# A change to a kernel

A Trainium2 kernel in raw Bass. Each change is traced through the code before it is run; then its result is given, and at the end why.

## The inputs

From the reference program:

~~~python
kernel_name = 'mk_seq_postln_d1_jaxref_r4_0fdc2e'
_drawn_inputs = setup_inputs
def setup_inputs(seed: int=0):
    np.random.seed(seed)
    _w = jnp.asarray
    def _L0_attn_setup():
        import jax, jax.numpy as jnp
        import numpy as np
        LN_EPS = 1e-05
        def _phi(x):
            return jax.nn.elu(x) + 1.0
        key = jax.random.key(seed)
        ks = jax.random.split(key, 5)
        B, N, D = (4, 2048, 256)
        s = 1.0 / np.sqrt(D)
        return {'H': jax.random.normal(ks[0], (B, N, D), dtype=jnp.float32), 'W_qkv': jax.random.normal(ks[1], (3 * D, D), dtype=jnp.float32) * s, 'b_qkv': jax.random.normal(ks[2], (3 * D,), dtype=jnp.float32) * 0.01, 'W_proj': jax.random.normal(ks[3], (D, D), dtype=jnp.float32) * s, 'b_proj': jax.random.normal(ks[4], (D,), dtype=jnp.float32) * 0.01, 'gamma': jnp.ones((D,), dtype=jnp.float32), 'beta': jnp.zeros((D,), dtype=jnp.float32)}
    _L0_attn_in = _L0_attn_setup()
    def _L0_ffn_setup():
        import jax, jax.numpy as jnp
        import numpy as np
        B, S, H = (4, 512, 256)
        E = 8
        GS = 2
        NG = E // GS
        F = int(H * 4 * (2.0 / 3.0))
        key = jax.random.key(seed)
        ks = jax.random.split(key, 7)
        sc_h = 1.0 / np.sqrt(H)
        sc_f = 1.0 / np.sqrt(F)
        return {'x': jax.random.normal(ks[0], (B, S, H), dtype=jnp.float32), 'Wr': jax.random.normal(ks[1], (H, E), dtype=jnp.float32) * sc_h, 'br': jnp.zeros((E,), dtype=jnp.float32), 'W_up': jax.random.normal(ks[2], (NG, H, F), dtype=jnp.float32) * sc_h, 'b_up': jax.random.normal(ks[3], (NG, F), dtype=jnp.float32) * 0.01, 'W_down': jax.random.normal(ks[4], (E, F, H), dtype=jnp.float32) * sc_f, 'b_down': jax.random.normal(ks[5], (E, H), dtype=jnp.float32) * 0.01}
    _L0_ffn_in = _L0_ffn_setup()
    _d = {'L0_attn_H': _L0_attn_in['H'], 'L0_attn_W_qkv': _L0_attn_in['W_qkv'], 'L0_attn_b_qkv': _L0_attn_in['b_qkv'], 'L0_attn_W_proj': _L0_attn_in['W_proj'], 'L0_attn_b_proj': _L0_attn_in['b_proj'], 'L0_attn_gamma': _L0_attn_in['gamma'], 'L0_attn_beta': _L0_attn_in['beta'], 'L0_ffn_Wr': _L0_ffn_in['Wr'], 'L0_ffn_br': _L0_ffn_in['br'], 'L0_ffn_W_up': _L0_ffn_in['W_up'], 'L0_ffn_b_up': _L0_ffn_in['b_up'], 'L0_ffn_W_down': _L0_ffn_in['W_down'], 'L0_ffn_b_down': _L0_ffn_in['b_down']}
    _x0 = _d['L0_attn_H']
    _d['L0_attn_H'] = jax.random.normal(jax.random.fold_in(jax.random.key(seed), 1), (1, 4096, 256), dtype=_x0.dtype)
    del _x0
    return _d
def setup_inputs(seed=0):
    import zlib
    import numpy as np
    out = dict(_drawn_inputs(seed))
    spreads = {'L0_attn_gamma': (1.0, 0.2), 'L0_attn_beta': (0.0, 0.1), 'L0_ffn_br': (0.0, 0.1)}
    factors = {'L0_ffn_b_up': 25.214, 'L0_ffn_b_down': 8.0}
    for name, (base, spread) in spreads.items():
        noise = np.random.default_rng([zlib.crc32(name.encode()), seed]).standard_normal(out[name].shape)
        drawn = base * np.exp(spread * noise) if base else spread * noise
        out[name] = jnp.asarray(drawn.astype(out[name].dtype))
    for name, factor in factors.items():
        out[name] = (out[name] * factor).astype(out[name].dtype)
    return out
~~~

## The kernel

This version passes the check below. Parts that the changes do not touch are left out, as marked.

~~~python
from contextlib import ExitStack
import numpy as np
import concourse.bass as bass
from concourse import mybir
P = 128
ALU = mybir.AluOpType
ACT = mybir.ActivationFunctionType
AX = mybir.AxisListType
F32 = mybir.dt.float32
BF16 = mybir.dt.bfloat16
I32 = mybir.dt.int32
N = 4096
D = 256
C = D // P
HEADS = 16
HD = D // HEADS
HH = HEADS // C
TB = 4
BLK = TB * P
NT = N // P
NB = NT // TB
E = 8
GS = 2
G = E // GS
F = int(D * 4 * (2.0 / 3.0))
FT = -(-F // P)
FR = F - (FT - 1) * P
KSEL = N // E
KT = KSEL // P
EPS = 1e-5
ROW = D + E
HC = D + 2
CH = 2 * P
NCH = N // CH
BITS = 30
RB = 2
ROUNDS = BITS // RB
CAND = (1 << RB) - 1
C_ID, C_HEAD, C_SAME, C_BEFORE, C_IOTA = (P * i for i in range(5))
C_HEAD8 = 5 * P
C_FOUR = C_HEAD8 + HH
C_TILE = C_FOUR + KT
C_PART = C_TILE + NT
C_HALF = C_PART + 1
C_EPS = C_HALF + TB
C_NEG = C_EPS + TB
C_ALL = C_NEG + TB
R_BK, R_BP, R_GAMMA, R_BETA = (D * i for i in range(4))
R_BR = 4 * D
R_ALL = R_BR + E
PER = N // 2 // P
HALF = PER // TB
def constants():
    p = np.arange(P)
    c = np.zeros((P, C_ALL), np.float32)
    c[:, C_ID:C_ID + P] = np.eye(P)
    c[:, C_HEAD:C_HEAD + P] = p[:, None] // HD == p // HD
    c[:, C_SAME:C_SAME + P] = p[:, None] % E == p % E
    c[:, C_BEFORE:C_BEFORE + P] = (p[:, None] % E == p % E) & (p[:, None] < p)
    c[:, C_IOTA:C_IOTA + P] = p
    c[:, C_HEAD8:C_HEAD8 + HH] = p[:, None] // HD == np.arange(HH)
    c[:, C_FOUR:C_FOUR + KT] = np.arange(KT)
    c[:, C_TILE:C_TILE + NT] = np.arange(NT)
    c[:, C_PART] = p
    c[:, C_HALF:C_HALF + TB] = -0.5
    c[:, C_EPS:C_EPS + TB] = EPS
    c[:, C_NEG:C_NEG + TB] = -1.0
    steps = [j << (BITS - RB * (r + 1)) for r in range(ROUNDS) for j in range(1, CAND + 1)]
    return c, np.tile(np.array(steps, np.int32), (P, 1))
def build(nc, x, xt, xtq, wqkv, bq, bv, wp, rows, wr, wup, bup, wdn, cst, steps, out):
    with ExitStack() as ctx:
        def sb(name, shape, dt=F32):
            return ctx.enter_context(nc.sbuf_tensor(name, shape, dt))
        def sem(name):
            return ctx.enter_context(nc.semaphore(name))
        table = nc.dram_tensor("table", [N, ROW], F32, kind="Internal").ap()
        ysum = nc.dram_tensor("ysum", [N, D], F32, kind="Internal").ap()
        ps = ctx.enter_context(nc.psum_tensor("ps", [P, 8, 512], F32))
        cs = sb("cs", [P, C_ALL])
        stp = sb("stp", [P, ROUNDS * CAND], I32)
        rw = sb("rw", [P, R_ALL])
        wqkv_s = sb("wqkv_s", [P, C, 3 * D])
        wp_s = sb("wp_s", [P, C, D])
        wr_s = sb("wr_s", [P, C, E])
# ... lines 85 to 87 left out
        h_all = sb("h_all", [P, NT, HC])
        ht_all = sb("ht_all", [P, C, N])
# ... lines 90 to 101 left out
        den = sb("den", [P, TB, HEADS])
        rden = sb("rden", [P, TB, HEADS])
        att = sb("att", [P, TB, D])
        att_t = sb("att_t", [P, TB, C, P])
        zb = sb("zb", [P, TB, D])
        zn = sb("zn", [P, 2, D])
        st = sb("st", [P, 2, 6])
        mv = sb("mv", [P, TB, 2])
        mv2 = sb("mv2", [P, TB, 2])
        ve = sb("ve", [P, TB])
        ve2 = sb("ve2", [P, TB])
        rstd = sb("rstd", [P, TB])
        rstd2 = sb("rstd2", [P, TB])
        xx = sb("xx", [P, 2, D])
        xb = sb("xb", [P, TB, D])
        us = sb("us", [P, TB, D])
        x1 = sb("x1", [P, TB, D])
        x1t = sb("x1t", [P, TB, C, P])
        lg = sb("lg", [P, NT, E])
        mx = sb("mx", [P, NT])
        sm = sb("sm", [P, NT])
# ... lines 123 to 160 left out
        s_keyw = sem("s_keyw")
        s_wts = sem("s_wts")
        s_ring = [sem(f"s_ring{i}") for i in range(2)]
        s_h = [sem(f"s_h{i}") for i in range(2)]
        s_ht = [sem(f"s_ht{i}") for i in range(2)]
        s_ones = sem("s_ones")
        s_kmm = sem("s_kmm")
        s_kx = sem("s_kx")
# ... lines 169 to 171 left out
        s_khmm = sem("s_khmm")
# ... lines 173 to 177 left out
        s_qmm = sem("s_qmm")
        s_qact = sem("s_qact")
        s_qread = sem("s_qread")
        s_q = sem("s_q")
        s_amm = sem("s_amm")
        s_den = sem("s_den")
        s_att = sem("s_att")
        s_attin = [sem(f"s_attin{i}") for i in range(2)]
        s_attmm = sem("s_attmm")
        s_attt = sem("s_attt")
        s_zmm = sem("s_zmm")
        s_zb = sem("s_zb")
        s_st = sem("s_st")
        s_st2 = sem("s_st2")
        s_mv = sem("s_mv")
        s_ve = sem("s_ve")
        s_rs = sem("s_rs")
        s_xx = sem("s_xx")
        s_xb = sem("s_xb")
        s_zn = sem("s_zn")
        s_us = sem("s_us")
        s_mv2 = sem("s_mv2")
        s_ve2 = sem("s_ve2")
        s_rs2 = sem("s_rs2")
        s_x1 = sem("s_x1")
        s_x1out = sem("s_x1out")
        s_x1free = sem("s_x1free")
        s_x1mm = sem("s_x1mm")
        s_x1t = sem("s_x1t")
        s_lmm = sem("s_lmm")
        s_lg = sem("s_lg")
        s_soft = sem("s_soft")
# ... lines 210 to 249 left out
        ident = cs[:, C_ID:C_ID + P]
# ... lines 251 to 255 left out
        xtq_t = xtq.rearrange("(c p) n -> p c n", p=P)
        block = ctx.enter_context(nc.Block())
        def pair_steps(eng, step):
            for j in range(4):
                step(0, j, "first")
            with eng.Fori(1, NB // 2 - 1) as i:
                for j in range(4):
                    step(i, j, "loop")
            for j in range(4):
                step(NB // 2 - 1, j, "last")
            for j in range(2):
                step(NB // 2, j, "drain")
        def tile_steps(eng, step):
            for kind, begin, end in (("attend", 0, HALF), ("begin", HALF, HALF + 1), ("both", HALF + 1, NB - 1),
                                     ("attended", NB - 1, NB), ("rows", NB, NB + HALF - 1),
                                     ("last", NB + HALF - 1, NB + HALF), ("drain", NB + HALF, NB + HALF + 1)):
                if end - begin == 1:
                    for t in range(TB):
                        step(begin, t, kind)
                else:
                    with eng.Fori(begin, end) as n:
                        for t in range(TB):
                            step(n, t, kind)
        def attends(kind):
            return kind in ("attend", "begin", "both", "attended")
        def prefetches(kind):
            return kind in ("attend", "begin", "both")
        def has_row(kind, t, lag):
            return {"attend": False, "begin": t >= lag, "drain": t < lag}.get(kind, True)
        def stand(eng, semaphore, value):
            eng.wait_ge(semaphore, value)
            eng.sem_inc(s_stood, 1)
        def has(kind, t, lag):
            return {"first": t >= lag, "drain": t < lag}.get(kind, True)
        @block.sync
        def _(sp):
            sp.dma_start(wqkv_s[:, :, D:2 * D], wqkv.rearrange("(c p) e -> p c e", p=P)[:, :, D:2 * D]).then_inc(s_keyw, 16)
            sp.dma_start(rw[:], rows).then_inc(s_keyw, 16)
            def load_block(i, half):
                b = 2 * i + half
                cols = bass.ds(b * BLK, BLK)
                sp.dma_start(ht_ring[:, half], xt_t[:, :, cols]).then_inc(s_ring[half], 16)
                sp.dma_start(h_all[:, bass.ds(b * TB, TB), 0:D], x_t[:, bass.ds(b * TB, TB), :]).then_inc(s_h[half], 16)
            load_block(0, 0)
            load_block(0, 1)
            sp.dma_start(cs[:], cst).then_inc(s_wts, 16)
            sp.dma_start(stp[:], steps).then_inc(s_wts, 16)
            for half in (0, 1):
                sp.dma_start(wqkv_s[:, :, 2 * D * half:2 * D * half + D],
                             wqkv.rearrange("(c p) e -> p c e", p=P)[:, :, 2 * D * half:2 * D * half + D]).then_inc(s_wts, 16)
            sp.dma_start(wp_s[:], wp.rearrange("(c p) e -> p c e", p=P)).then_inc(s_wts, 16)
            sp.dma_start(wr_s[:], wr.rearrange("(c p) e -> p c e", p=P)).then_inc(s_wts, 16)
            sp.dma_start(bq_s[:], bq).then_inc(s_wts, 16)
            sp.dma_start(bv_s[:], bv).then_inc(s_wts, 16)
            sp.dma_start(bup_s[:], bup).then_inc(s_wts, 16)
            with sp.Fori(1, NB // 2) as i:
                for half in range(2):
                    stand(sp, s_kmm, 4 * i + (2 * half - 2))
                    stand(sp, s_h[half], 16 * i)
                    load_block(i, half)
            with sp.Fori(0, NB // 2) as i:
                for half in range(2):
                    cols = bass.ds((2 * i + half) * BLK, BLK)
                    sp.dma_start(ht_all[:, :, cols], xtq_t[:, :, cols]).then_inc(s_ht[half], 16)
                    stand(sp, s_ht[half], 16 * i + 16)
            def load_up(g):
                sp.dma_start(wup_s[:], wup[bass.ds(g, 1)].rearrange("g (c p) f -> p (g c) f", p=P)).then_inc(s_wup, 16)
            def load_down(e):
                full = (FT - 1) * P
                sp.dma_start(wdn_s[:, 0:FT - 1, :],
                             wdn[bass.ds(e, 1), 0:full, :].rearrange("g (f p) d -> p (g f) d", p=P)).then_inc(s_wdn, 16)
                sp.dma_start(wdn_s[0:FR + 1, FT - 1:FT, :],
                             wdn[bass.ds(e, 1), full:F + 1, :].rearrange("g p d -> p g d")).then_inc(s_wdn, 16)
            load_up(0)
            load_down(0)
            def store_tile(n, t):
                stand(sp, s_x1, TB * n + (t + 1))
                tile = TB * n + t
                sp.dma_start(table_t[:, bass.ds(tile, 1), 0:D], x1[:, t:t + 1, :]).then_inc(s_x1out, 16)
                sp.dma_start(ysum_t[:, bass.ds(tile, 1), :], x1[:, t:t + 1, :]).then_inc(s_x1out, 16)
                stand(sp, s_x1out, 32 * TB * n + 32 * (t + 1))
                sp.sem_inc(s_x1free, 1)
# ... lines 338 to 367 left out
        def _(pe):
            def keys(i, j, kind):
# ... lines 370 to 380 left out
                if has(kind, j, 2):
                    back = j - 2
                    pe.wait_ge(s_key, 4 * i + (back + 1))
                    if j % 2 == 0:
                        if j == 0:
                            pe.wait_ge(s_h[1], 16 * i)
                        else:
                            pe.wait_ge(s_h[0], 16 * i + 16)
                    for u in range(2):
                        for c in range(C):
                            begins = kind == "first" and back == 0 and u == 0
                            ends_ = kind == "drain" and j == 1 and u == 1
                            mm = pe.matmul(ps[:, 2 + c, 0:HC], key[:, back % 4, u, c * P:(c + 1) * P],
                                           h_all[:, bass.ds(i * 8 + (2 * back + u), 1), :].rearrange("p a h -> p (a h)"),
                                           start=begins, stop=ends_, skip_group_check=True)
                    mm.then_inc(s_khmm, 1)
            pe.wait_ge(s_keyw, 32)
            pe.wait_ge(s_ones, 1)
            pair_steps(pe, keys)
            pe.wait_ge(s_wts, 16 * 9)
            pe.wait_ge(s_kh, 2)
            for c in range(C):
                for h in range(C):
                    pe.transpose(ps[:, 4, h * D + c * P:h * D + (c + 1) * P], kh[:, c, h * P:(h + 1) * P], ident)
# ... lines 405 to 412 left out
                              start=(h == 0), stop=False)
                mm = pe.matmul(ps[:, 6, half], k1row[:, half], bv_s[:, half], start=False, stop=True)
            mm.then_inc(s_kvmm, 1)
            pe.wait_ge(s_ht[0], 16 * (NB // 2))
            pe.wait_ge(s_ht[1], 16 * (NB // 2))
            def queries(n, m):
                for c in range(C):
                    mm = pe.matmul(ps[:, m, :], wqkv_s[:, c, m * P:(m + 1) * P], ht_all[:, c, bass.ds(n * BLK, BLK)],
                                   start=(c == 0), stop=(c == C - 1))
                mm.then_inc(s_qmm, 1)
            def tokens(n, t, kind):
                row = TB * (n - HALF) + t
                if attends(kind):
                    if t == 0:
                        pe.wait_ge(s_q, C * n + C)
                    pe.wait_ge(s_att, TB * n + (t + 1))
                    for c in range(C):
                        mm = pe.matmul(ps[:, 2 + t % 2, c * (P + HH):(c + 1) * (P + HH)], qt[:, c, t * P:(t + 1) * P],
                                       kvk[:, c, :], start=True, stop=True)
                    mm.then_inc(s_amm, 1)
                if has_row(kind, t, 1):
                    pe.wait_ge(s_attt, row)
                    pe.wait_ge(s_zb, row)
                    for c in range(C):
                        mm = pe.matmul(ps[:, 5 + (t - 1) % 2, 0:D], att_t[:, (t - 1) % TB, c, :], wp_s[:, c, :],
                                       start=(c == 0), stop=(c == C - 1))
                    mm.then_inc(s_zmm, 1)
                if has_row(kind, t, 4):
                    pe.wait_ge(s_x1t, row - 3)
                    for c in range(C):
                        mm = pe.matmul(ps[:, 7, D:D + E], x1t[:, t, c, :], wr_s[:, c, :], start=(c == 0), stop=(c == C - 1))
                    mm.then_inc(s_lmm, 1)
                if prefetches(kind) and t < C:
                    pe.wait_ge(s_qread, C * n + (t + 1))
                    queries(n + 1, t)
                if has_row(kind, t, 0):
                    pe.wait_ge(s_attin[t % 2], 32 * (n - HALF) + 16 * (t // 2 + 1))
                    for c in range(C):
                        mm = pe.transpose(ps[:, 4, c * P:(c + 1) * P], att[:, t, c * P:(c + 1) * P], ident)
                    mm.then_inc(s_attmm, 1)
                if has_row(kind, t, 3):
                    pe.wait_ge(s_x1, row - 2)
                    if has_row(kind, t, 4):
                        pe.wait_ge(s_lg, row - 3)
                    for c in range(C):
                        mm = pe.transpose(ps[:, 7, c * P:(c + 1) * P], x1[:, (t - 3) % TB, c * P:(c + 1) * P], ident)
                    mm.then_inc(s_x1mm, 1)
            for m in range(C):
                queries(0, m)
            pe.wait_ge(s_kv, 1)
            tile_steps(pe, tokens)
            pe.wait_ge(s_prob, 1)
            for h in range(2):
                mm = pe.transpose(ps[:, 0, h * P:(h + 1) * P], prob[:, h * NCH:(h + 1) * NCH, :].rearrange("p i e -> p (i e)"), ident)
            mm.then_inc(s_svmm, 1)
            with pe.Fori(0, ROUNDS) as r:
                pe.wait_ge(s_cnt, r + 1)
                pe.matmul(ps[:, 1, 0:CAND], cs[:, C_SAME:C_SAME + P], cnt[:], start=True, stop=True).then_inc(s_tot, 1)
            pe.wait_ge(s_sel, 1)
            pe.matmul(ps[:, 1, 0:1], cs[:, C_SAME:C_SAME + P], ends[:, 0:1], start=True, stop=True)
            pe.matmul(ps[:, 1, 1:2], cs[:, C_BEFORE:C_BEFORE + P], scan[:, CH - 1:CH], start=True, stop=True).then_inc(s_tot, 1)
            pe.wait_ge(s_sel, 2)
            pe.matmul(ps[:, 1, 0:1], cs[:, C_BEFORE:C_BEFORE + P], place[:, CH - 1:CH], start=True, stop=True).then_inc(s_tot, 1)
# ... lines 476 to 479 left out
            def lists(e):
                pe.wait_ge(s_hot, e + 1)
                for s in range(NT):
                    mm = pe.matmul(ps[:, 6, 0:2 * KT], hot[:, s, :], pay[:, s].rearrange("p w k -> p (w k)"),
                                   start=(s == 0), stop=(s == NT - 1))
                mm.then_inc(s_idmm, 1)
            def turn(e):
                pe.wait_ge(s_gat, 16 * KT * e + 16 * KT)
                for c in range(C):
                    for k in range(KT):
                        mm = pe.transpose(ps[:, 2 + c, k * P:(k + 1) * P], xg[:, k, c * P:(c + 1) * P], ident)
                mm.then_inc(s_xtmm, 1)
# ... lines 492 to 526 left out
        def _(dve):
            dve.memset(h_all[:, :, D:HC], 1.0).then_inc(s_ones, 1)
            dve.sem_inc(s_kx, 2)
            def keys(i, j, kind):
                if has(kind, j, 0):
# ... lines 532 to 534 left out
                    dve.tensor_tensor(kx[:, j % 2, :].rearrange("p (u d) -> p u d", u=2),
                                      ps[:, j % 2, :].rearrange("p (u d) -> p u d", u=2),
                                      rw[:, R_BK:R_BK + D].unsqueeze(1).to_broadcast([P, 2, D]), ALU.add).then_inc(s_kx, 1)
                if has(kind, j, 1):
                    dve.wait_ge(s_kexp, 4 * i + j)
                    b = (j - 1) % 2
                    dve.scalar_tensor_tensor(out=key[:, (j - 1) % 4].rearrange("p u d -> p (u d)"), in0=kx[:, b, :], scalar=0.0,
                                             in1=kexp[:, b, :], op0=ALU.max, op1=ALU.add).then_inc(s_key, 1)
            dve.wait_ge(s_keyw, 32)
            pair_steps(dve, keys)
            dve.wait_ge(s_khmm, NT // 2)
            for c in range(C):
                dve.tensor_copy(kh[:, c, :], ps[:, 2 + c, 0:HC]).then_inc(s_kh, 1)
# ... lines 548 to 554 left out
            dve.wait_ge(s_kvmm, 1)
            dve.tensor_tensor(kvk[:, :, 0:P], ps[:, 6, 0:D].rearrange("p (c v) -> p c v", c=C),
                              cs[:, C_HEAD:C_HEAD + P].unsqueeze(1).to_broadcast([P, C, P]), ALU.mult).then_inc(s_kv, 1)
            def make_q(n):
                for m in range(C):
                    dve.wait_ge(s_qread, C * n + (m + 1))
                    dve.scalar_tensor_tensor(out=qt[:, m, :], in0=qexp[:, m, :], scalar=1.0, in1=qrel[:, m, :],
                                             op0=ALU.min, op1=ALU.add).then_inc(s_q, 1)
            def tokens(n, t, kind):
                tile = TB * (n - HALF) + t
                if has_row(kind, t, 2):
                    u = (t - 2) % TB
                    dve.wait_ge(s_rs, tile - 1)
                    dve.tensor_scalar(zn[:, 0, :], zb[:, u, :], mv[:, u, 0:1], rstd[:, u:u + 1],
                                      ALU.subtract, ALU.mult).then_inc(s_zn, 1)
                    dve.wait_ge(s_zn, 2 * tile - 3)
                    dve.tensor_tensor(zn[:, 1, :], zn[:, 0, :], rw[:, R_GAMMA:R_GAMMA + D], ALU.mult).then_inc(s_zn, 1)
                    dve.wait_ge(s_zn, 2 * tile - 2)
                    dve.wait_ge(s_xb, tile - 1)
                    dve.tensor_tensor(us[:, u, :], zn[:, 1, :], xb[:, u, :], ALU.add).then_inc(s_us, 1)
                    dve.wait_ge(s_us, tile - 1)
                    dve.bn_stats(st[:, 1, :], us[:, u, :]).then_inc(s_st2, 1)
                if attends(kind):
                    dve.wait_ge(s_amm, TB * n + (t + 1))
                    bank = ps[:, 2 + t % 2, 0:C * (P + HH)].rearrange("p (c w) -> p c w", c=C)
                    dve.tensor_scalar(den[:, t].rearrange("p (c h) -> p c h", c=C), bank[:, :, P:P + HH], 1e-6, None,
                                      ALU.max).then_inc(s_den, 1)
                    dve.wait_ge(s_den, 2 * TB * n + (2 * t + 1))
                    dve.reciprocal(rden[:, t, :], den[:, t, :]).then_inc(s_den, 1)
                if has_row(kind, t, 2):
                    stand(dve, s_st2, tile - 1)
                    dve.bn_aggr(mv2[:, (t - 2) % TB, :], st[:, 1, :]).then_inc(s_mv2, 1)
                if attends(kind):
                    w = 0 if kind == "attend" else 1
                    j = bass.ds(TB * (n - HALF * w) + t, 1)
                    dve.wait_ge(s_den, 2 * TB * n + (2 * t + 2))
                    dve.tensor_tensor(heads[:, PER * w:PER * (w + 1), :].rearrange("p (c h) (j d) -> p c h j d", c=C, j=PER)[:, :, :, j, :].rearrange("p c h j d -> p c h (j d)"),
                                      bank[:, :, 0:P].rearrange("p c (h d) -> p c h d", h=HH),
                                      rden[:, t, :].rearrange("p (c h) -> p c h", c=C).unsqueeze(3).to_broadcast([P, C, HH, HD]),
                                      ALU.mult).then_inc(s_att, 1)
                if prefetches(kind) and t == TB - 1:
                    make_q(n + 1)
                if has_row(kind, t, 3):
                    u = (t - 3) % TB
                    dve.wait_ge(s_rs2, tile - 2)
                    dve.wait_ge(s_x1free, tile - 2)
                    dve.tensor_scalar(x1[:, u, :], us[:, u, :], mv2[:, u, 0:1], rstd2[:, u:u + 1],
                                      ALU.subtract, ALU.mult).then_inc(s_x1, 1)
                if has_row(kind, t, 4):
                    dve.wait_ge(s_lmm, tile - 3)
                    dve.tensor_tensor(lg[:, bass.ds(tile - 4, 1), :].rearrange("p a e -> p (a e)"), ps[:, 7, D:D + E],
                                      rw[:, R_BR:R_BR + E], ALU.add).then_inc(s_lg, 1)
                if has_row(kind, t, 1):
                    u = (t - 1) % TB
                    dve.wait_ge(s_zmm, tile)
                    dve.tensor_tensor(zb[:, u, :], ps[:, 5 + u % 2, 0:D], rw[:, R_BP:R_BP + D], ALU.add).then_inc(s_zb, 1)
                    dve.wait_ge(s_zb, tile + 2)
                    dve.bn_stats(st[:, 0, :], zb[:, u, :]).then_inc(s_st, 1)
                    stand(dve, s_st, tile)
                    dve.bn_aggr(mv[:, u, :], st[:, 0, :]).then_inc(s_mv, 1)
            dve.sem_inc(s_att, 2)
            dve.sem_inc(s_zb, 2)
            make_q(0)
            tile_steps(dve, tokens)
            wide = [P, NT, E]
            dve.wait_ge(s_lg, NT)
            dve.tensor_reduce(mx[:], lg[:], AX.X, ALU.max).then_inc(s_soft, 1)
            dve.wait_ge(s_soft, 1)
            dve.tensor_tensor(prob[:], lg[:], mx[:].unsqueeze(2).to_broadcast(wide), ALU.subtract).then_inc(s_soft, 1)
            dve.wait_ge(s_exp, 1)
            dve.tensor_reduce(sm[:], lg[:], AX.X, ALU.add).then_inc(s_soft, 1)
            dve.wait_ge(s_soft, 3)
            dve.reciprocal(mx[:], sm[:]).then_inc(s_soft, 1)
            dve.wait_ge(s_soft, 4)
            dve.tensor_tensor(prob[:], lg[:], mx[:].unsqueeze(2).to_broadcast(wide), ALU.mult).then_inc(s_prob, 1)
            dve.memset(thr[:], 0.0).then_inc(s_thr, 1)
            dve.memset(mid[0:64, FT - 1, :], 1.0).then_inc(s_midone, 1)
# ... lines 632 to 689 left out
            def numbers(e, k):
                dve.wait_ge(s_idmm, e + 1)
                dve.tensor_copy(idp[:], ps[:, 6, 0:2 * KT]).then_inc(s_idp, 1)
                dve.wait_ge(s_idp, e + 1)
                dve.scalar_tensor_tensor(out=idx[:, k, :], in0=idp[:, 0:KT], scalar=float(P), in1=idp[:, KT:2 * KT],
                                         op0=ALU.mult, op1=ALU.add).then_inc(s_idx, 1)
            def gates(e, k):
                dve.wait_ge(s_gat, 16 * KT * e + 16 * KT)
                dve.tensor_copy(gate[:, k, :].unsqueeze(2), xg[:, :, bass.ds(D + e, 1)]).then_inc(s_gate, 1)
# ... lines 699 to 720 left out
            def last_norm(i, half):
                b = 2 * i + half
                dve.wait_ge(s_yin[half], 16 * i + 16)
                dve.wait_ge(s_fnm, 2 * b + 2)
                for t in range(TB):
                    dve.bn_stats(fst[:, t % 2, :], h_all[:, bass.ds(b * TB + t, 1), 0:D].rearrange("p a d -> p (a d)")).then_inc(s_fst, 1)
                    stand(dve, s_fst, TB * b + (t + 1))
                    dve.bn_aggr(fmv[:, half, t, :], fst[:, t % 2, :]).then_inc(s_fmv, 1)
# ... lines 729 to 732 left out
        def _(act):
            def keys(i, j, kind):
# ... lines 735 to 740 left out
                act.wait_ge(s_kneg, 4 * i + (j + 1))
                act.activation(kexp[:, j % 2, :], kneg[:, j % 2, :], ACT.Exp, scale=-1.0).then_inc(s_kexp, 1)
            pair_steps(act, keys)
            def queries(n, m):
                act.wait_ge(s_qmm, C * n + (m + 1))
                act.activation(qrel[:, m, :], ps[:, m, :], ACT.Relu, bias=bq_s[:, m:m + 1])
                act.activation(qexp[:, m, :], ps[:, m, :], ACT.Exp, bias=bq_s[:, m:m + 1]).then_inc(s_qread, 1)
            def regroup(row, t):
                act.dma_start(att[:, t % TB:t % TB + 1, :], heads[:, bass.ds(row, 1), :]).then_inc(s_attin[t % 2], 16)
            def tokens(n, t, kind):
                tile = TB * (n - HALF) + t
                if prefetches(kind) and t < C:
                    act.wait_ge(s_q, C * n + (t + 1))
                    queries(n + 1, t)
                if kind == "begin" and t == 0:
                    act.wait_ge(s_att, PER + 2)
                    for row in range(2):
                        regroup(row, row)
                if has_row(kind, t, 0):
                    act.wait_ge(s_attmm, tile + 1)
                    act.copy(att_t[:, t].rearrange("p c k -> p (c k)"), ps[:, 4, 0:D]).then_inc(s_attt, 1)
                if has_row(kind, t, 3):
                    act.wait_ge(s_x1mm, tile - 2)
                    act.copy(x1t[:, (t - 3) % TB].rearrange("p c k -> p (c k)"), ps[:, 7, 0:D]).then_inc(s_x1t, 1)
                if has_row(kind, t, 0) and not (kind == "last" and t >= TB - 2):
                    if kind == "attended" and t == TB - 2:
                        act.wait_ge(s_att, NT + 2)
                    regroup(tile + 2, t + 2)
            act.wait_ge(s_wts, 16 * 9)
            for m in range(C):
                queries(0, m)
            tile_steps(act, tokens)
            act.wait_ge(s_soft, 2)
            act.activation(lg[:], prob[:], ACT.Exp).then_inc(s_exp, 1)
            def turn(e):
                act.wait_ge(s_xtmm, e + 1)
                for c in range(C):
                    act.copy(xgt[:, c, :], ps[:, 2 + c, :]).then_inc(s_xt, 1)
            def expert(g, k, last):
                e = GS * g + k
                for f in range(FT):
# ... lines 782 to 794 left out
            def last_norm(i, half):
                b = 2 * i + half
                stand(act, s_fnm, 2 * b + 6)
                for t in range(TB):
                    row = h_all[:, bass.ds(b * TB + t, 1), 0:D].rearrange("p a d -> p (a d)")
                    act.activation(row, row, ACT.Identity, bias=fnm[:, half, t:t + 1], scale=frs[:, half, t:t + 1]).then_inc(s_fin, 1)
# ... lines 801 to 805 left out
        def _(pool):
            def tokens(n, t, kind):
                tile = TB * (n - HALF) + t
                if has_row(kind, t, 2):
                    u = (t - 2) % TB
                    pool.wait_ge(s_mv2, tile - 1)
                    pool.tensor_tensor(ve2[:, u:u + 1], mv2[:, u, 1:2], cs[:, C_EPS:C_EPS + 1], ALU.add).then_inc(s_ve2, 1)
                    pool.wait_ge(s_ve2, tile - 1)
                    pool.tensor_tensor(rstd2[:, u:u + 1], ve2[:, u:u + 1], cs[:, C_HALF:C_HALF + 1], ALU.pow).then_inc(s_rs2, 1)
                if has_row(kind, t, 1):
                    u = (t - 1) % TB
                    row = h_all[:, bass.ds(tile - 1, 1), 0:D].rearrange("p a d -> p (a d)")
                    pool.tensor_tensor(xx[:, u % 2, :], row, row, ALU.add).then_inc(s_xx, 1)
                    pool.wait_ge(s_xx, tile)
                    pool.tensor_tensor(xb[:, u, :], xx[:, u % 2, :], rw[:, R_BETA:R_BETA + D], ALU.add).then_inc(s_xb, 1)
                    pool.wait_ge(s_mv, tile)
                    pool.tensor_tensor(ve[:, u:u + 1], mv[:, u, 1:2], cs[:, C_EPS:C_EPS + 1], ALU.add).then_inc(s_ve, 1)
                    pool.wait_ge(s_ve, tile)
                    pool.tensor_tensor(rstd[:, u:u + 1], ve[:, u:u + 1], cs[:, C_HALF:C_HALF + 1], ALU.pow).then_inc(s_rs, 1)
            pool.wait_ge(s_keyw, 32)
            pool.wait_ge(s_wts, 16 * 9)
            for half in range(2):
                pool.wait_ge(s_h[half], 16 * (NB // 2))
            tile_steps(pool, tokens)
            pool.wait_ge(s_x1out, 32 * NT)
            pool.wait_ge(s_probout, 16)
            def gather(e, k, slot_used):
                if slot_used:
                    pool.wait_ge(s_xtmm, e)
                    pool.wait_ge(s_gate, e)
                stand(pool, s_idx, e + 1)
                for j in range(KT):
                    pool.indirect_dma_start(out=xg[:, j, :], out_offset=None, in_=table[:, :],
                                            in_offset=bass.IndirectOffsetOnAxis(ap=idx[:, k, j:j + 1], axis=0)).then_inc(s_gat, 16)
# ... lines 840 to 871 left out
def kernel(L0_attn_H, L0_attn_W_qkv, L0_attn_b_qkv, L0_attn_W_proj, L0_attn_b_proj, L0_attn_gamma, L0_attn_beta,
# ... lines 873 to 901 left out
    for name, a in ins.items():
        a = np.ascontiguousarray(a)
        arrays[name] = a
        args.append(nc.dram_tensor(name, a.shape, mybir.dt.from_np(a.dtype), kind="ExternalInput").ap())
    args.append(nc.dram_tensor("out", (N, D), F32, kind="ExternalOutput").ap())
# ... lines 907 to 910 left out
~~~

## The check

Each version is built for the chip and then run in the instruction-level simulator with its race detector on. The run must end, and the outputs must be finite and agree with the reference within bounds. A version can fail by a data race, a semaphore race, a deadlock, NaN or inf, wrong values, a read of memory that it has not written, or a refusal by the build. The simulator fills memory that was never written with NaN and refuses most reads of bytes that still belong to an earlier tile. The race detector takes semaphore waits and drains, with what follows from them, as order. Queue order serves between TensorE's matmuls and transposes, except in the row-tile case below; on another engine it does not order a compute instruction's write after an earlier compute instruction's read, whatever the distance. It also counts as data races, when nothing orders them, two engines on one PSUM bank and 32-partition quadrant, reads included; two matmuls from different row tiles of one tiling mode into one bank and quadrant; and two Pool instructions in which different Q7 cores both read or both write the same 16 partitions, the cores being counted from each operand's start partition. A wait on an engine's compute instruction covers its earlier compute instructions. Most reads of SBUF or PSUM bytes last written under another tensor's name are refused, padding included.

## Change 1, to the kernel above

~~~diff
--- before.py
+++ after.py
@@ -44,11 +44,13 @@
 C_HALF = C_PART + 1
 C_EPS = C_HALF + TB
 C_NEG = C_EPS + TB
-C_ALL = C_NEG + TB
+C_PICK = C_NEG + TB
+C_ALL = C_PICK + P
 R_BK, R_BP, R_GAMMA, R_BETA = (D * i for i in range(4))
 R_BR = 4 * D
 R_ALL = R_BR + E
 PER = N // 2 // P
+PARTS = 3
 HALF = PER // TB
 def constants():
     p = np.arange(P)
@@ -65,6 +67,7 @@
     c[:, C_HALF:C_HALF + TB] = -0.5
     c[:, C_EPS:C_EPS + TB] = EPS
     c[:, C_NEG:C_NEG + TB] = -1.0
+    c[:, C_PICK:C_PICK + P] = ((p % 32 == 0) & (p // 32 < PARTS))[:, None]
     steps = [j << (BITS - RB * (r + 1)) for r in range(ROUNDS) for j in range(1, CAND + 1)]
     return c, np.tile(np.array(steps, np.int32), (P, 1))
 def build(nc, x, xt, xtq, wqkv, bq, bv, wp, rows, wr, wup, bup, wdn, cst, steps, out):
@@ -102,21 +105,22 @@
         den = sb("den", [P, TB, HEADS])
         rden = sb("rden", [P, TB, HEADS])
         att = sb("att", [P, TB, D])
-        att_t = sb("att_t", [P, TB, C, P])
-        zb = sb("zb", [P, TB, D])
-        zn = sb("zn", [P, 2, D])
+        turned = sb("turned", [P, TB, 2 * C, P])
+        zg = sb("zg", [P, TB, D])
         st = sb("st", [P, 2, 6])
         mv = sb("mv", [P, TB, 2])
         mv2 = sb("mv2", [P, TB, 2])
         ve = sb("ve", [P, TB])
         ve2 = sb("ve2", [P, TB])
+        nm = sb("nm", [P, TB])
         rstd = sb("rstd", [P, TB])
         rstd2 = sb("rstd2", [P, TB])
-        xx = sb("xx", [P, 2, D])
-        xb = sb("xb", [P, TB, D])
+        shift2 = sb("shift2", [P, TB])
         us = sb("us", [P, TB, D])
         x1 = sb("x1", [P, TB, D])
-        x1t = sb("x1t", [P, TB, C, P])
+        bp_left = sb("bp_left", [P, D])
+        bp_parts = sb("bp_parts", [PARTS * 32, D], BF16)
+        pick_parts = sb("pick_parts", [PARTS * 32, P], BF16)
         lg = sb("lg", [P, NT, E])
         mx = sb("mx", [P, NT])
         sm = sb("sm", [P, NT])
@@ -162,7 +166,8 @@
         s_wts = sem("s_wts")
         s_ring = [sem(f"s_ring{i}") for i in range(2)]
         s_h = [sem(f"s_h{i}") for i in range(2)]
-        s_ht = [sem(f"s_ht{i}") for i in range(2)]
+        s_ht = sem("s_ht")
+        s_x2b = sem("s_x2b")
         s_ones = sem("s_ones")
         s_kmm = sem("s_kmm")
         s_kx = sem("s_kx")
@@ -183,27 +188,25 @@
         s_den = sem("s_den")
         s_att = sem("s_att")
         s_attin = [sem(f"s_attin{i}") for i in range(2)]
-        s_attmm = sem("s_attmm")
-        s_attt = sem("s_attt")
+        s_parts = sem("s_parts")
+        s_turnmm = sem("s_turnmm")
+        s_turned = sem("s_turned")
         s_zmm = sem("s_zmm")
-        s_zb = sem("s_zb")
         s_st = sem("s_st")
         s_st2 = sem("s_st2")
         s_mv = sem("s_mv")
+        s_zg = sem("s_zg")
         s_ve = sem("s_ve")
         s_rs = sem("s_rs")
-        s_xx = sem("s_xx")
-        s_xb = sem("s_xb")
-        s_zn = sem("s_zn")
         s_us = sem("s_us")
         s_mv2 = sem("s_mv2")
         s_ve2 = sem("s_ve2")
+        s_nm = sem("s_nm")
         s_rs2 = sem("s_rs2")
+        s_shift2 = sem("s_shift2")
         s_x1 = sem("s_x1")
         s_x1out = sem("s_x1out")
         s_x1free = sem("s_x1free")
-        s_x1mm = sem("s_x1mm")
-        s_x1t = sem("s_x1t")
         s_lmm = sem("s_lmm")
         s_lg = sem("s_lg")
         s_soft = sem("s_soft")
@@ -308,16 +311,18 @@
             sp.dma_start(bq_s[:], bq).then_inc(s_wts, 16)
             sp.dma_start(bv_s[:], bv).then_inc(s_wts, 16)
             sp.dma_start(bup_s[:], bup).then_inc(s_wts, 16)
+            def load_queries(b):
+                cols = bass.ds(b * BLK, BLK)
+                sp.dma_start(ht_all[:, :, cols], xtq_t[:, :, cols]).then_inc(s_ht, 16)
             with sp.Fori(1, NB // 2) as i:
                 for half in range(2):
                     stand(sp, s_kmm, 4 * i + (2 * half - 2))
                     stand(sp, s_h[half], 16 * i)
                     load_block(i, half)
-            with sp.Fori(0, NB // 2) as i:
-                for half in range(2):
-                    cols = bass.ds((2 * i + half) * BLK, BLK)
-                    sp.dma_start(ht_all[:, :, cols], xtq_t[:, :, cols]).then_inc(s_ht[half], 16)
-                    stand(sp, s_ht[half], 16 * i + 16)
+            load_queries(0)
+            with sp.Fori(1, NB) as b:
+                stand(sp, s_ht, 16 * b)
+                load_queries(b)
             def load_up(g):
                 sp.dma_start(wup_s[:], wup[bass.ds(g, 1)].rearrange("g (c p) f -> p (g c) f", p=P)).then_inc(s_wup, 16)
             def load_down(e):
@@ -329,7 +334,7 @@
             load_up(0)
             load_down(0)
             def store_tile(n, t):
-                stand(sp, s_x1, TB * n + (t + 1))
+                stand(sp, s_x1, TB * n + (t + 1 + TB))
                 tile = TB * n + t
                 sp.dma_start(table_t[:, bass.ds(tile, 1), 0:D], x1[:, t:t + 1, :]).then_inc(s_x1out, 16)
                 sp.dma_start(ysum_t[:, bass.ds(tile, 1), :], x1[:, t:t + 1, :]).then_inc(s_x1out, 16)
@@ -394,10 +399,19 @@
                                            h_all[:, bass.ds(i * 8 + (2 * back + u), 1), :].rearrange("p a h -> p (a h)"),
                                            start=begins, stop=ends_, skip_group_check=True)
                     mm.then_inc(s_khmm, 1)
+            def queries(n, m):
+                for c in range(C):
+                    mm = pe.matmul(ps[:, m, :], wqkv_s[:, c, m * P:(m + 1) * P], ht_all[:, c, bass.ds(n * BLK, BLK)],
+                                   start=(c == 0), stop=(c == C - 1))
+                mm.then_inc(s_qmm, 1)
             pe.wait_ge(s_keyw, 32)
             pe.wait_ge(s_ones, 1)
             pair_steps(pe, keys)
             pe.wait_ge(s_wts, 16 * 9)
+            pe.wait_ge(s_kx, NT // 2 + 2)
+            pe.wait_ge(s_ht, 16)
+            for m in range(C):
+                queries(0, m)
             pe.wait_ge(s_kh, 2)
             for c in range(C):
                 for h in range(C):
@@ -413,15 +427,31 @@
                               start=(h == 0), stop=False)
                 mm = pe.matmul(ps[:, 6, half], k1row[:, half], bv_s[:, half], start=False, stop=True)
             mm.then_inc(s_kvmm, 1)
-            pe.wait_ge(s_ht[0], 16 * (NB // 2))
-            pe.wait_ge(s_ht[1], 16 * (NB // 2))
-            def queries(n, m):
-                for c in range(C):
-                    mm = pe.matmul(ps[:, m, :], wqkv_s[:, c, m * P:(m + 1) * P], ht_all[:, c, bass.ds(n * BLK, BLK)],
-                                   start=(c == 0), stop=(c == C - 1))
-                mm.then_inc(s_qmm, 1)
             def tokens(n, t, kind):
                 row = TB * (n - HALF) + t
+                if has_row(kind, t, 1):
+                    pe.wait_ge(s_turned, row + 1)
+                    pe.wait_ge(s_zg, row)
+                    bank = ps[:, 5 + (t - 1) % 2, 0:D]
+                    pe.matmul(bank, pick_parts[:], bp_parts[:], start=True, stop=False)
+                    for c in range(C):
+                        mm = pe.matmul(bank, turned[:, (t - 1) % TB, c, :], wp_s[:, c, :], start=False, stop=(c == C - 1))
+                    mm.then_inc(s_zmm, 1)
+                turns = 0
+                if has_row(kind, t, 0) or has_row(kind, t, 3):
+                    pe.wait_ge(s_turned, row + 1)
+                if has_row(kind, t, 0):
+                    pe.wait_ge(s_attin[t % 2], 32 * (n - HALF) + 16 * (t // 2 + 1))
+                    for c in range(C):
+                        mm = pe.transpose(ps[:, 4, c * P:(c + 1) * P], att[:, t, c * P:(c + 1) * P], ident)
+                    turns = 1
+                if has_row(kind, t, 3):
+                    pe.wait_ge(s_x1, row - 2 + TB)
+                    for c in range(C):
+                        mm = pe.transpose(ps[:, 4, D + c * P:D + (c + 1) * P], x1[:, (t - 3) % TB, c * P:(c + 1) * P], ident)
+                    turns = 1
+                if turns:
+                    mm.then_inc(s_turnmm, 1)
                 if attends(kind):
                     if t == 0:
                         pe.wait_ge(s_q, C * n + C)
@@ -430,36 +460,19 @@
                         mm = pe.matmul(ps[:, 2 + t % 2, c * (P + HH):(c + 1) * (P + HH)], qt[:, c, t * P:(t + 1) * P],
                                        kvk[:, c, :], start=True, stop=True)
                     mm.then_inc(s_amm, 1)
-                if has_row(kind, t, 1):
-                    pe.wait_ge(s_attt, row)
-                    pe.wait_ge(s_zb, row)
-                    for c in range(C):
-                        mm = pe.matmul(ps[:, 5 + (t - 1) % 2, 0:D], att_t[:, (t - 1) % TB, c, :], wp_s[:, c, :],
-                                       start=(c == 0), stop=(c == C - 1))
-                    mm.then_inc(s_zmm, 1)
-                if has_row(kind, t, 4):
-                    pe.wait_ge(s_x1t, row - 3)
-                    for c in range(C):
-                        mm = pe.matmul(ps[:, 7, D:D + E], x1t[:, t, c, :], wr_s[:, c, :], start=(c == 0), stop=(c == C - 1))
-                    mm.then_inc(s_lmm, 1)
                 if prefetches(kind) and t < C:
                     pe.wait_ge(s_qread, C * n + (t + 1))
+                    if t == 0:
+                        pe.wait_ge(s_ht, 16 * n + 32)
                     queries(n + 1, t)
-                if has_row(kind, t, 0):
-                    pe.wait_ge(s_attin[t % 2], 32 * (n - HALF) + 16 * (t // 2 + 1))
+                if has_row(kind, t, 3):
+                    pe.wait_ge(s_turned, row + 2)
                     for c in range(C):
-                        mm = pe.transpose(ps[:, 4, c * P:(c + 1) * P], att[:, t, c * P:(c + 1) * P], ident)
-                    mm.then_inc(s_attmm, 1)
-                if has_row(kind, t, 3):
-                    pe.wait_ge(s_x1, row - 2)
-                    if has_row(kind, t, 4):
-                        pe.wait_ge(s_lg, row - 3)
-                    for c in range(C):
-                        mm = pe.transpose(ps[:, 7, c * P:(c + 1) * P], x1[:, (t - 3) % TB, c * P:(c + 1) * P], ident)
-                    mm.then_inc(s_x1mm, 1)
-            for m in range(C):
-                queries(0, m)
+                        mm = pe.matmul(ps[:, 7, bass.ds((row - 3) * E, E)], turned[:, t, C + c, :], wr_s[:, c, :],
+                                       start=(c == 0), stop=(c == C - 1))
+                    mm.then_inc(s_lmm, 1)
             pe.wait_ge(s_kv, 1)
+            pe.wait_ge(s_parts, 8)
             tile_steps(pe, tokens)
             pe.wait_ge(s_prob, 1)
             for h in range(2):
@@ -540,6 +553,14 @@
                     b = (j - 1) % 2
                     dve.scalar_tensor_tensor(out=key[:, (j - 1) % 4].rearrange("p u d -> p (u d)"), in0=kx[:, b, :], scalar=0.0,
                                              in1=kexp[:, b, :], op0=ALU.max, op1=ALU.add).then_inc(s_key, 1)
+                if kind in ("loop", "last"):
+                    double(4 * i + (j - 4))
+            def double(pair):
+                dve.wait_ge(s_khmm, pair + 1)
+                tiles = h_all[:, bass.ds(2 * pair, 2), 0:D]
+                dve.scalar_tensor_tensor(out=tiles, in0=tiles, scalar=2.0,
+                                         in1=rw[:, R_BETA:R_BETA + D].unsqueeze(1).to_broadcast([P, 2, D]),
+                                         op0=ALU.mult, op1=ALU.add).then_inc(s_x2b, 1)
             dve.wait_ge(s_keyw, 32)
             pair_steps(dve, keys)
             dve.wait_ge(s_khmm, NT // 2)
@@ -555,6 +576,21 @@
             dve.wait_ge(s_kvmm, 1)
             dve.tensor_tensor(kvk[:, :, 0:P], ps[:, 6, 0:D].rearrange("p (c v) -> p c v", c=C),
                               cs[:, C_HEAD:C_HEAD + P].unsqueeze(1).to_broadcast([P, C, P]), ALU.mult).then_inc(s_kv, 1)
+            for pair in range(NT // 2 - 4, NT // 2):
+                double(pair)
+            dve.tensor_copy(pick_parts[:], cs[0:PARTS * 32, C_PICK:C_PICK + P]).then_inc(s_parts, 1)
+            dve.tensor_copy(bp_parts[:], rw[0:PARTS * 32, R_BP:R_BP + D]).then_inc(s_parts, 1)
+            done = 2
+            for part in range(1, PARTS):
+                at = slice(32 * part, 32 * part + 32)
+                src = rw[at, R_BP:R_BP + D]
+                for _ in range(part):
+                    dve.wait_ge(s_parts, done)
+                    dve.tensor_tensor(bp_left[at, :], src, bp_parts[at, :], ALU.subtract).then_inc(s_parts, 1)
+                    dve.wait_ge(s_parts, done + 1)
+                    dve.tensor_copy(bp_parts[at, :], bp_left[at, :]).then_inc(s_parts, 1)
+                    src = bp_left[at, :]
+                    done += 2
             def make_q(n):
                 for m in range(C):
                     dve.wait_ge(s_qread, C * n + (m + 1))
@@ -565,13 +601,11 @@
                 if has_row(kind, t, 2):
                     u = (t - 2) % TB
                     dve.wait_ge(s_rs, tile - 1)
-                    dve.tensor_scalar(zn[:, 0, :], zb[:, u, :], mv[:, u, 0:1], rstd[:, u:u + 1],
-                                      ALU.subtract, ALU.mult).then_inc(s_zn, 1)
-                    dve.wait_ge(s_zn, 2 * tile - 3)
-                    dve.tensor_tensor(zn[:, 1, :], zn[:, 0, :], rw[:, R_GAMMA:R_GAMMA + D], ALU.mult).then_inc(s_zn, 1)
-                    dve.wait_ge(s_zn, 2 * tile - 2)
-                    dve.wait_ge(s_xb, tile - 1)
-                    dve.tensor_tensor(us[:, u, :], zn[:, 1, :], xb[:, u, :], ALU.add).then_inc(s_us, 1)
+                    dve.wait_ge(s_zg, tile + 1)
+                    dve.wait_ge(s_x1, tile - 1)
+                    dve.scalar_tensor_tensor(out=us[:, u, :], in0=zg[:, u, :], scalar=rstd[:, u:u + 1],
+                                             in1=h_all[:, bass.ds(tile - 2, 1), 0:D].rearrange("p a d -> p (a d)"),
+                                             op0=ALU.mult, op1=ALU.add).then_inc(s_us, 1)
                     dve.wait_ge(s_us, tile - 1)
                     dve.bn_stats(st[:, 1, :], us[:, u, :]).then_inc(s_st2, 1)
                 if attends(kind):
@@ -594,30 +628,25 @@
                                       ALU.mult).then_inc(s_att, 1)
                 if prefetches(kind) and t == TB - 1:
                     make_q(n + 1)
-                if has_row(kind, t, 3):
-                    u = (t - 3) % TB
-                    dve.wait_ge(s_rs2, tile - 2)
-                    dve.wait_ge(s_x1free, tile - 2)
-                    dve.tensor_scalar(x1[:, u, :], us[:, u, :], mv2[:, u, 0:1], rstd2[:, u:u + 1],
-                                      ALU.subtract, ALU.mult).then_inc(s_x1, 1)
-                if has_row(kind, t, 4):
-                    dve.wait_ge(s_lmm, tile - 3)
-                    dve.tensor_tensor(lg[:, bass.ds(tile - 4, 1), :].rearrange("p a e -> p (a e)"), ps[:, 7, D:D + E],
-                                      rw[:, R_BR:R_BR + E], ALU.add).then_inc(s_lg, 1)
                 if has_row(kind, t, 1):
                     u = (t - 1) % TB
+                    bank = ps[:, 5 + u % 2, 0:D]
                     dve.wait_ge(s_zmm, tile)
-                    dve.tensor_tensor(zb[:, u, :], ps[:, 5 + u % 2, 0:D], rw[:, R_BP:R_BP + D], ALU.add).then_inc(s_zb, 1)
-                    dve.wait_ge(s_zb, tile + 2)
-                    dve.bn_stats(st[:, 0, :], zb[:, u, :]).then_inc(s_st, 1)
+                    dve.bn_stats(st[:, 0, :], bank).then_inc(s_st, 1)
                     stand(dve, s_st, tile)
                     dve.bn_aggr(mv[:, u, :], st[:, 0, :]).then_inc(s_mv, 1)
+                    dve.wait_ge(s_mv, tile)
+                    dve.scalar_tensor_tensor(out=zg[:, u, :], in0=bank, scalar=mv[:, u, 0:1], in1=rw[:, R_GAMMA:R_GAMMA + D],
+                                             op0=ALU.subtract, op1=ALU.mult).then_inc(s_zg, 1)
             dve.sem_inc(s_att, 2)
-            dve.sem_inc(s_zb, 2)
+            dve.sem_inc(s_zg, 2)
             make_q(0)
             tile_steps(dve, tokens)
             wide = [P, NT, E]
-            dve.wait_ge(s_lg, NT)
+            dve.wait_ge(s_lmm, NT)
+            dve.tensor_tensor(lg[:], ps[:, 7, 0:NT * E].rearrange("p (s e) -> p s e", e=E),
+                              rw[:, R_BR:R_BR + E].unsqueeze(1).to_broadcast([P, NT, E]), ALU.add).then_inc(s_lg, 1)
+            dve.wait_ge(s_lg, 1)
             dve.tensor_reduce(mx[:], lg[:], AX.X, ALU.max).then_inc(s_soft, 1)
             dve.wait_ge(s_soft, 1)
             dve.tensor_tensor(prob[:], lg[:], mx[:].unsqueeze(2).to_broadcast(wide), ALU.subtract).then_inc(s_soft, 1)
@@ -749,23 +778,30 @@
                 act.dma_start(att[:, t % TB:t % TB + 1, :], heads[:, bass.ds(row, 1), :]).then_inc(s_attin[t % 2], 16)
             def tokens(n, t, kind):
                 tile = TB * (n - HALF) + t
-                if prefetches(kind) and t < C:
-                    act.wait_ge(s_q, C * n + (t + 1))
-                    queries(n + 1, t)
                 if kind == "begin" and t == 0:
                     act.wait_ge(s_att, PER + 2)
                     for row in range(2):
                         regroup(row, row)
-                if has_row(kind, t, 0):
-                    act.wait_ge(s_attmm, tile + 1)
-                    act.copy(att_t[:, t].rearrange("p c k -> p (c k)"), ps[:, 4, 0:D]).then_inc(s_attt, 1)
-                if has_row(kind, t, 3):
-                    act.wait_ge(s_x1mm, tile - 2)
-                    act.copy(x1t[:, (t - 3) % TB].rearrange("p c k -> p (c k)"), ps[:, 7, 0:D]).then_inc(s_x1t, 1)
+                first = 0 if has_row(kind, t, 0) else C
+                last = 2 * C if has_row(kind, t, 3) else C
+                if first < last:
+                    act.wait_ge(s_turnmm, tile + 1)
+                    act.copy(turned[:, t, first:last, :].rearrange("p c k -> p (c k)"), ps[:, 4, first * P:last * P]).then_inc(s_turned, 1)
+                if prefetches(kind) and t < C:
+                    act.wait_ge(s_q, C * n + (t + 1))
+                    queries(n + 1, t)
+                if has_row(kind, t, 2):
+                    u = (t - 2) % TB
+                    act.wait_ge(s_shift2, tile - 1)
+                    act.wait_ge(s_x1free, tile - 1)
+                    act.activation(x1[:, u, :], us[:, u, :], ACT.Identity, bias=shift2[:, u:u + 1],
+                                   scale=rstd2[:, u:u + 1]).then_inc(s_x1, 1)
                 if has_row(kind, t, 0) and not (kind == "last" and t >= TB - 2):
                     if kind == "attended" and t == TB - 2:
                         act.wait_ge(s_att, NT + 2)
                     regroup(tile + 2, t + 2)
+            act.sem_inc(s_turned, 1)
+            act.sem_inc(s_x1, TB)
             act.wait_ge(s_wts, 16 * 9)
             for m in range(C):
                 queries(0, m)
@@ -810,22 +846,19 @@
                     u = (t - 2) % TB
                     pool.wait_ge(s_mv2, tile - 1)
                     pool.tensor_tensor(ve2[:, u:u + 1], mv2[:, u, 1:2], cs[:, C_EPS:C_EPS + 1], ALU.add).then_inc(s_ve2, 1)
+                    pool.tensor_tensor(nm[:, u:u + 1], mv2[:, u, 0:1], cs[:, C_NEG:C_NEG + 1], ALU.mult).then_inc(s_nm, 1)
                     pool.wait_ge(s_ve2, tile - 1)
                     pool.tensor_tensor(rstd2[:, u:u + 1], ve2[:, u:u + 1], cs[:, C_HALF:C_HALF + 1], ALU.pow).then_inc(s_rs2, 1)
+                    pool.wait_ge(s_nm, tile - 1)
+                    pool.wait_ge(s_rs2, tile - 1)
+                    pool.tensor_tensor(shift2[:, u:u + 1], nm[:, u:u + 1], rstd2[:, u:u + 1], ALU.mult).then_inc(s_shift2, 1)
                 if has_row(kind, t, 1):
                     u = (t - 1) % TB
-                    row = h_all[:, bass.ds(tile - 1, 1), 0:D].rearrange("p a d -> p (a d)")
-                    pool.tensor_tensor(xx[:, u % 2, :], row, row, ALU.add).then_inc(s_xx, 1)
-                    pool.wait_ge(s_xx, tile)
-                    pool.tensor_tensor(xb[:, u, :], xx[:, u % 2, :], rw[:, R_BETA:R_BETA + D], ALU.add).then_inc(s_xb, 1)
                     pool.wait_ge(s_mv, tile)
                     pool.tensor_tensor(ve[:, u:u + 1], mv[:, u, 1:2], cs[:, C_EPS:C_EPS + 1], ALU.add).then_inc(s_ve, 1)
                     pool.wait_ge(s_ve, tile)
                     pool.tensor_tensor(rstd[:, u:u + 1], ve[:, u:u + 1], cs[:, C_HALF:C_HALF + 1], ALU.pow).then_inc(s_rs, 1)
-            pool.wait_ge(s_keyw, 32)
             pool.wait_ge(s_wts, 16 * 9)
-            for half in range(2):
-                pool.wait_ge(s_h[half], 16 * (NB // 2))
             tile_steps(pool, tokens)
             pool.wait_ge(s_x1out, 32 * NT)
             pool.wait_ge(s_probout, 16)
~~~

### Trace

1. Inventory, in diff order.
 - Constants gain `C_PICK` (128 columns of `cs`) and `PARTS = 3`.
 - Buffers: `att_t`, `x1t`, `zb`, `zn`, `xx`, `xb` go; `turned`, `zg`, `nm`, `shift2`, `bp_left`, `bp_parts`, `pick_parts` come.
 - Semaphores: `s_ht` becomes one; `s_x2b`, `s_parts`, `s_turnmm`, `s_turned`, `s_zg`, `s_nm`, `s_shift2` are new.
 - SP: `load_queries` per block; `store_tile` waits on an `s_x1` offset by TB.
 - PE: `queries(0, m)` moves before the kh transposes; the projection bias becomes a bf16 matmul in banks 5/6; both transposes share bank 4; logits gather in bank 7.
 - DVE: `double` turns `h_all` into 2x+beta; bias parts; shorter norm; one `lg` add at the end.
 - ACT: merged copy, and `x1` by Identity.
 - Pool: `nm` and `shift2` added, `xx`/`xb` and the `s_keyw`/`s_h` waits removed.

2. Space. Removed: 4096+4096+2048+2048+4096+4096 = 20480 bytes per partition. Added: 8192+4096+1024+512+256+16+16+512 = 14624. The total shrinks.

3. Query loads. SP issues block 0, then waits `16 * b` before block b, so at most one load is in flight on `s_ht`. PE needs 16 for block 0 and `16 * n + 32` for block n+1; the largest prefetch is n=6, value 128 = 8 loads. The last load needs no SP wait, since PE takes it.

4. Early `queries(0, m)` writes banks 0 and 1. Could DVE still read them? `kx` makes 16 increments after the initial 2, and `pe.wait_ge(s_kx, NT // 2 + 2)` is 18, so every printed DVE read is over. The kv setup between (partly left out) and the ACT half of `keys` are not printed; no printed line shows another user of those banks there.

5. `double`. With NB//2 = 4, steps i=1,2,3 give pairs 0–3, 4–7 and 8–11, and the later loop 12–15: each once. It waits `s_khmm, pair + 1`, after PE's read of that pair, and PE had waited for the load. Cycle check: at step s DVE waits for khmm of pair s-4, issued at PE step s-2 on a key made at DVE step s-3. It advances.
 Nothing printed waits on `s_x2b`, yet `us` reads `h_all` on the same engine, and the Trainium skill says the Vector engine's drain does not make a read-after-write safe. The later `dve.wait_ge(s_parts, done)` waits for DVE instructions issued after all sixteen `double`s, and that covers them.

6. Bias parts. `s_parts` reaches 2 by the copies, 4 after part 1, 8 after part 2, with a wait before every dependent operation. Partition 32 holds the first residual and 64 the second: the first pass puts r1 in `bp_left`, the next subtracts bf16(r1). `pick_parts` is one on partitions 0, 32, 64 and zero elsewhere, so the matmul adds three bf16 pieces of `b_proj` to every row. All 96 partitions are written first. Operands of each DVE instruction share start partitions. `cs` has arrived: `s_kvmm` follows PE's `s_wts` wait.

7. Bias matmul legality. Both operands are bf16, K=96 from partition 0, output fp32, 256 columns of one bank. `start=True` is only on the first of three matmuls; the others accumulate in the same columns. A 96-partition operand starts at the first row group and is taken as a full-height tile, so no second row tile appears.

8. Banks 5/6. At PE step row, `s_zg >= row` with 2 initial means rows to row-3 are finished. Row-1 uses the bank of row-3, whose last DVE read is the `zg` instruction itself. Row 1: wait 1, initial 2. Row 32: wait 32, 30 done plus 2. First use of bank 6 is behind `s_kv`.

9. Bank 4 and `turned`. `s_turned` starts at 1; PE step row waits row+1, so ACT's copy of step row-1 is complete before either transpose writes. `s_turnmm` rises once per step, 0 to 34, matching `tile + 1`. Begin t=0..2 copies only `0:C`, t=3 copies all four parts, drain t=0..2 copies `C:2C`; each was transposed in that step. The projection at row reads slot row-1, covered by row+1. Logits wait row+2. Slot reuse four steps later waits on a later `s_turnmm`, which covers the old PE reads.

10. Bank 7. Columns `(row - 3) * E` run from 0 to 248 over rows 3 to 34, 32 groups. Each `start` clears the bank's bits but, as the Trainium skill states, not its data, and groups are closed in sequence, so earlier logits survive. DVE reads once after `s_lmm` reaches NT = 32, and then waits `s_lg, 1`.

11. `x1` and `us`. DVE at tile waits `s_x1 >= tile-1`; less TB that is rows to tile-6, the former owner of slot u. ACT at tile writes row tile-2 with `s_x1free, tile - 1`, the same row+1 rule as the removed wait (row tile-3 waited tile-2). PE's old transpose reads are covered by ACT's `s_turnmm` wait in that step. SP's `t + 1 + TB` and PE's `row - 2 + TB` both name the right row.

12. Pool. `shift2` is -mean*rstd2 and waits for `s_nm` and `s_rs2`. Slot reuse of `nm`, `rstd2`, `shift2` is ordered through `s_mv2`, and that of `mv2` by DVE's own wait on `s_x1`, since DVE's `us` waited on the `x1` that consumed them. All start at partition 0. The removed `s_keyw` and `s_h` waits served only the deleted reads of `rw` and `h_all` there.

13. DVE statistics. `st[:, 1]` is rewritten at the next step after `s_us`, which covers the earlier `bn_aggr`; `st[:, 0]` after `s_mv`. `zg` reads one PSUM tensor. The algebra agrees: (z-mean)*gamma*rstd + 2x + beta.

14. Deadlock at the tightest point. ACT at tile 14 waits `s_att, NT + 2`, needing DVE step 15, needing PE step 15. That PE step wants `s_turned` 16 (copy of step 14, issued earlier in ACT's step) and `x1` row 12, also issued in ACT step 14 before the regroup wait. Attin for row 15 was issued at step 13. No cycle. At begin, ACT wants 18 on `s_att`, met by sixteen heads from n=0..3 that need nothing from ACT's step (4,0).

15. Weighing. No printed wait is short, no count is off. The riskiest new access is the unwaited `h_all` read after `double`, closed by the `s_parts` waits. Remaining doubt lies in the unprinted users of banks 0 and 1 during the kv setup and in the mixed-dtype accumulation group. The forecast is a pass.

Verdict before the run: it passes the check (chance of passing: 80 in 100).

### Result

The version passed the check.

## Why change 1 passed

A near version failed with a data race:

~~~text
RaceCondition: Single-core race (core 0)
READ(zg) without proper synchronization with prior op WRITE(zg) which is DVE instruction #131, but this READ is only synchronized with DVE instructions through #130.
Prior Instruction I-2020 : DVE TensorScalarPtr wait:S[s_mv]>=1 out=[dt.float32@zg_set:[[1024, 128], [1, 256]]] in=[dt.float32@ps_set+2560:[[4096, 128], [1, 256]], dt.float32@mv_set:[[8, 128], [1, 1]], dt.float32@rw_set+512:[[1032, 128], [1, 256]]] op0=AluOpType.subtract reverse0=False op1=AluOpType.mult reverse1=False apply_transpose=False is_tensor_scalar_addr=False is_scalar_tensor_tensor=True is_tensor_tensor_scan=False negate_second_output=False  update:S[s_zg]++1
[cut]
~~~

From that version to this one:

~~~diff
--- before.py
+++ after.py
@@ -602,4 +602,5 @@
                     u = (t - 2) % TB
                     dve.wait_ge(s_rs, tile - 1)
+                    dve.wait_ge(s_zg, tile + 1)
                     dve.wait_ge(s_x1, tile - 1)
                     dve.scalar_tensor_tensor(out=us[:, u, :], in0=zg[:, u, :], scalar=rstd[:, u:u + 1],
~~~

The fragile place is the read of `zg[:, u, :]` that makes `us`. The `zg` write is the last DVE instruction of a step, issued after `bn_aggr` raises `s_mv`. Pool's path to `s_rs` starts from `pool.wait_ge(s_mv, tile)`, so `dve.wait_ge(s_rs, tile - 1)` orders DVE only through that `bn_aggr`.

`dve.wait_ge(s_zg, tile + 1)` closes it. At step `tile` the row needed is `tile - 2`, so `tile - 1` writes plus the initial 2 make exactly `tile + 1`; at tile 2 the wait is 3.

The near version lacks only this line. Its message gives the prior write as the `zg` instruction with `S[s_mv]>=1`, #131, and the read as ordered only through #130, likely that `bn_aggr`. The visible text does not name the reader; the differing line makes it the `us` instruction. The deciding rule is the check's own: waits and drains count as order, DVE queue order does not. The Trainium skill agrees that the Vector engine's drain does not make a same-engine read-after-write safe.

The old kernel needed no such wait: `zb` was written before the `bn_stats` and `bn_aggr` behind `s_mv`, so `s_rs` covered it. Now `zg` needs `mv` and falls after it.

On a chip. No chip run of this version is shown, and a pass in the simulator leaves that open.

The trace in hindsight. The forecast was right. The counts recompute: 20480 bytes removed, 14624 added; `s_parts` 8; `s_ht` 128; logit columns 0 to 248.

The pass was carried by steps 3 to 14 together, but none names `dve.wait_ge(s_zg, tile + 1)` or the `us` read of `zg`. Step 8 treats `s_zg` only for PE's reuse of banks 5 and 6, and step 15 ranks the `h_all` read as riskiest, so the access the near run broke on was not examined.

Step 4 left users of banks 0 and 1 open in left-out lines, and step 11's `s_x1free` rule depends on an initial credit not printed. Step 7's full-height tile was assumed. The result settles these doubts for the simulator only.

To carry over. When a fused operation moves a DVE result to after the instruction whose semaphore starts another engine's chain, check that the later DVE read is ordered after the new write, by a wait on the write's own semaphore or on that of a later DVE compute instruction, or by an explicit drain, because the chain's final semaphore no longer covers it.
